# A change to a kernel

A Trainium2 kernel in raw Bass. Each change is traced through the code before it is run; then its result is given, and at the end why.

## The inputs

From the reference program:

~~~python
kernel_name = 'mk_early_fusion_embed_d1_tok_img256_r4_35f27a'
~~~

The reference program's inputs, by name, type and shape:

~~~text
x: float32 [8, 64, 64, 3]
x_txt: int32 [8, 512]
fside_BS_continuous_positions: float32 [8, 512]
L0_tok_fc0_w: float32 [3, 64]
L0_tok_fc0_b: float32 [64]
L0_tok_w1r: float32 [4, 64, 64, 16, 16]
L0_tok_w1i: float32 [4, 64, 64, 16, 16]
L0_tok_w2r: float32 [4, 64, 64, 16, 16]
L0_tok_w2i: float32 [4, 64, 64, 16, 16]
L0_tok_pw_w: float32 [4, 64, 64]
L0_tok_pw_b: float32 [4, 64]
L0_tok_gamma: float32 [4, 64]
L0_tok_beta: float32 [4, 64]
L0_tok_fc1_w: float32 [64, 128]
L0_tok_fc1_b: float32 [128]
L0_tok_fc2_w: float32 [128, 1]
L0_tok_fc2_b: float32 [1]
L0_txt_emb: float32 [64, 64]
L0_txt_locality_shapes: float32 [64, 4]
L0_txt_w1: float32 [128, 64, 7]
L0_txt_b1: float32 [128]
L0_txt_w2: float32 [64, 128, 5]
L0_txt_b2: float32 [64]
L0_txt_w3: float32 [1, 64, 3]
L0_txt_b3: float32 [1]
L0_txt_multiscale_widths: float32 [4]
L0_txt_scale_weights: float32 [4]
L0_attn_A_diag: float32 [64]
L0_attn_G_diag: float32 [64]
L0_attn_dt: float32 [64]
L0_attn_Bmat: float32 [64, 64, 2]
L0_attn_Cmat: float32 [64, 64, 2]
L0_attn_D: float32 [64]
L0_ffn_router_w1: float32 [64, 32]
L0_ffn_router_b1: float32 [32]
L0_ffn_router_w2: float32 [32, 6]
L0_ffn_router_b2: float32 [6]
L0_ffn_expert_w1: float32 [6, 64, 64]
L0_ffn_expert_b1: float32 [6, 64]
L0_ffn_expert_w2: float32 [6, 64, 64]
L0_ffn_expert_b2: float32 [6, 64]
L0_ffn_expert_w3: float32 [6, 64, 64]
L0_ffn_expert_b3: float32 [6, 64]
~~~

## The kernel

This version passes the check below. Parts that the changes do not touch are left out, as marked.

~~~python
from contextlib import ExitStack
import concourse.bass as bass
from concourse import mybir
import numpy as np
F32 = mybir.dt.float32
I32 = mybir.dt.int32
ALU = mybir.AluOpType
ACT = mybir.ActivationFunctionType
AX_X = mybir.AxisListType.X
P = 128
B, BP = 8, 4
X = Y = 64
C = D = 64
LAYERS = 4
KX, KY = 32, 16
PX = X * Y
NPAIR = X // 2
S = 512
ST = S // P
SCALES = 4
L = X + S
TILES = B * L // P
TT = B * ST
T = 32
CH = L // T
E, EP = 6, 3
# ... lines 27 to 44 stand in the diff
            return ctx.enter_context(nc.sbuf_tensor(name, shape, dt))
        def sem(name):
            return ctx.enter_context(nc.semaphore(name))
# ... lines 48 to 57 stand in the diff
        banks = [ctx.enter_context(nc.psum_tensor(f"bank{i}", [P, 512], F32)) for i in range(8)]
        zdram = nc.dram_tensor("zdram", (4, 8, 4, 16, 64), F32).ap()
# ... lines 60 to 77 stand in the diff
        a_in = [sem(f"a_in{i}") for i in range(4)]
# ... lines 79 to 85 stand in the diff
        img_in = sem("img_in")
        ln_dve = sem("ln_dve"); ln_act = sem("ln_act"); tp_mm = sem("tp_mm"); tp_out = sem("tp_out")
        pw_mm = sem("pw_mm"); pw_out = sem("pw_out"); bu_mm = sem("bu_mm"); bu_out = sem("bu_out")
        st_mm = sem("st_mm"); st_out = sem("st_out"); cy_mm = sem("cy_mm"); cy_out = sem("cy_out")
        fx_mm = sem("fx_mm"); fx_out = sem("fx_out"); ao_mm = sem("ao_mm"); ao_out = sem("ao_out")
        tp2_mm = sem("tp2_mm"); tp2_out = sem("tp2_out")
        rh_mm = sem("rh_mm"); rh_act = sem("rh_act"); lg_mm = sem("lg_mm"); gate = sem("gate")
        gate_act = sem("gate_act"); gt_mm = sem("gt_mm"); gt_out = sem("gt_out")
# ... lines 94 to 117 stand in the diff
        sx4 = sx.rearrange("p (g c j) -> p g c j", c=CH, j=T)
        mp = hb1[:, 2 * B * L:2 * B * L + (T + 1) * P].rearrange("p (k n) -> p k n", n=P)
        cy = hb1[:, 14336:14336 + 16 * CH].rearrange("p (g c) -> p g c", c=CH)
# ... lines 121 to 128 left out
        wr1 = wring[:, :, :].rearrange("p a n -> p (a n)")
        lg = wr1[:, 0:216].rearrange("p (t e) -> p t e", e=E)
        pr = wr1[:, 216:432].rearrange("p (t e) -> p t e", e=E)
# ... lines 132 to 142 stand in the diff
            src = banks[4 + ky % 2][:, :].rearrange("p (b k) -> p b k", b=BP)
            for part in range(2):
# ... lines 145 to 150 left out
                eng.wait_ge(s_act, 8 * l + n // 2)
# ... lines 152 to 176 stand in the diff
                def z_read(ky):
                    sp.wait_ge(z_out[ky % 4], 64 * (4 * l + ky // 4 + 1))
                    sp.dma_start(z2[ky % 4], zdram[ky % 4].rearrange("k q (r b) o -> (k q r) (b o)", r=2)
                                 ).then_inc(z_in[ky % 4], 16)
                for ky in range(KY):
                    filled = sp.snap(16 * l + ky + 1)
                    if ky >= 4:
                        used = sp.snap(16 * l + ky - 3)
                        sp.wait_ge(i1_mm, used)
                    sp.wait_ge(zs_ready, filled)
                    for q in range(4):
                        sp.dma_start(zdram[ky % 4, :, q].rearrange("k m o -> m k o"),
                                     zs[ky % 2][32 * q:32 * q + 16, :].rearrange("m (k o) -> m k o", k=8)
# ... lines 190 to 196 stand in the diff
                             stage[0:8, 512 * (4 + b % 2):512 * (5 + b % 2)]).then_inc(img_in, 16)
                sp.wait_ge(img_in, 16 * (b + 1))
            sp.wait_ge(res, 9)
            for b in range(B):
                sp.dma_start(out[b, X:L, :].rearrange("(t p) d -> p t d", p=P),
                             w1t[:, ST * b:ST * (b + 1), :]).then_inc(stored, 16)
                sp.dma_start(out[b, 0:X, :], w1t[64 * (b % 2):64 * (b % 2) + 64, TT + b // 2, :]).then_inc(stored, 16)
            sp.wait_ge(stored, 32 * B)
        @block.gpsimd
        def _(pool):
            for i in range(2):
# ... lines 208 to 225 stand in the diff
            def link(ins):
                links[0] += 1
# ... lines 228 to 237 stand in the diff
                if b >= 2:
# ... lines 239 to 241 left out
                V.tensor_scalar(oh[i][0:64, 3:3 + S], t[0:64, :], c("vocab", slice(0, 64)), None, ALU.is_equal)
                V.tensor_scalar(oh[i][64:128, 2:2 + S], t[64:128, :], c("vocab", slice(64, 128)), None,
                                ALU.is_equal).then_inc(onehot, 1)
# ... lines 245 to 249 left out
            V.tensor_copy(embt[:, ST * (B - 1):ST * B, :],
                          banks[6][:, 0:ST * 68].rearrange("p (t e) -> p t e", e=68)).then_inc(emb_out, 1)
            dve.wait_ge(emb_out, B)
            lp = [embt[:, :, 64 + k] for k in range(4)]
            cen, ph, absw, amp, cxs = tv[:, 0], tv[:, 1], tv[:, 2], tv[:, 3], tv[:, 4]
            rw = [tv[:, 5 + s] for s in range(SCALES)]
            sw2 = tv[:, 10, 0:SCALES]
            link(V.tensor_scalar(tv[:, 9], lp[0], 0.05, None, ALU.mult))
# ... lines 258 to 329 stand in the diff
                dve.wait_ge(bn_mm, l + 1)
                m, v, om, ov = bn[:, 0:1], bn[:, 1:2], banks[0][:, 0:1], banks[0][:, 1:2]
                V.tensor_tensor(bn[:, 2:4], bn[:, 0:2], banks[0][:, 0:2], ALU.add)
                V.tensor_tensor(bn[:, 4:5], m, om, ALU.subtract).then_inc(bn_dve, 1)
# ... lines 334 to 338 left out
                V.tensor_tensor(bn[:, 8:9], bn[:, 5:6], bn[:, 6:7], ALU.add).then_inc(bn_dve, 1)
# ... lines 340 to 342 left out
                V.tensor_tensor(bn[:, 11:12], bn[:, 10:11], lcst[:, 129:130], ALU.mult).then_inc(bn_rs, 1)
                dve.wait_ge(bn_rs, 2 * l + 1)
# ... lines 345 to 350 stand in the diff
                    dve.wait_ge(img_in, 16 * (b - 1))
                V.tensor_scalar(stage[0:8, 512 * (4 + b % 2):512 * (5 + b % 2)], banks[4 + b % 2][0:8, :],
                                c("fc2_b", slice(0, 8)), None, ALU.add).then_inc(ft_ready, 1)
            def layer_norm(src, dst, tmp, k):
# ... lines 355 to 359 left out
                V.tensor_scalar(lnv[:, 3], lnv[:, 2], 1.0 / D, EPS, ALU.mult, ALU.add).then_inc(ln_dve, 1)
                dve.wait_ge(ln_act, k)
                link(V.reciprocal(lnv[:, 5], lnv[:, 4]))
# ... lines 363 to 368 stand in the diff
            link(V.tensor_tensor(o(1), dts, agd[:, 0:1], ALU.mult))
            link(V.tensor_tensor(o(2), agd[:, 1:2], o(1), ALU.subtract))
# ... lines 371 to 382 left out
            lo, hi = slice(0, 64), slice(64, 128)
# ... lines 384 to 387 left out
            V.tensor_scalar(mp[:, 1, 0:64], c("eye2"), o(10), None, ALU.mult)
            V.tensor_scalar(mp[:, 1, 64:128], c("eye2"), o(11), None, ALU.mult)
            V.tensor_scalar(mrow[:, 0:64], c("eye2"), o(12), None, ALU.mult)
            V.tensor_scalar(mrow[:, 64:128], c("eye2"), o(13), None, ALU.mult).then_inc(pw_out, 1)
# ... lines 392 to 397 left out
            link(V.tensor_tensor(w1, un, c("dvec").unsqueeze(1).to_broadcast([P, TILES, D]), ALU.mult))
# ... lines 399 to 439 left out
            for rank in range(2):
                top = (p1, p2)[rank]
                eq, sel, nxt = gv[:, 3 * rank], gv[:, 3 * rank + 1], gv[:, 3 * rank + 2]
# ... lines 443 to 463 left out
            for n in range(9):
                for k in range(EP):
# ... lines 466 to 471 left out
                    V.tensor_tensor(hb3[n % 2][:, 512 * k:512 * (k + 1)], banks[4 + m % 2][:, :],
                                    hb2[n % 2][:, 512 * k:512 * (k + 1)], ALU.mult).then_inc(gb_out, 1)
                dve.wait_ge(e3_mm, n + 1)
                V.tensor_tensor(w1t[:, 4 * n:4 * n + 4, :], banks[6 + n % 2][:, 0:256].rearrange("p (t d) -> p t d", d=D),
                                h2[:, 4 * n:4 * n + 4, :], ALU.add).then_inc(res, 1)
# ... lines 477 to 483 stand in the diff
                act.wait_ge(conv1_mm, b + 1)
                if b >= 2:
                    act.wait_ge(conv2_mm, b - 1)
                A(g1[i][:, 2:2 + S], banks[i][:, :], ACT.Gelu, bias=c("cb1")).then_inc(conv1_act, 1)
# ... lines 488 to 490 left out
                A(g2[i][:, 1:1 + S], banks[2 + i][0:64, :], ACT.Gelu, bias=c("cb2", slice(0, 64))).then_inc(conv2_act, 1)
# ... lines 492 to 522 stand in the diff
                        ins = A(dst, src, ACT.Copy)
# ... lines 524 to 557 stand in the diff
            for m in range(18):
                act.wait_ge(bu_mm, m + 1)
                A(sx[:, 512 * m:512 * (m + 1)], banks[4 + m % 2][:, :], ACT.Copy, scale=co[:, 0:1]).then_inc(bu_out, 1)
            act.wait_ge(ln_dve, 3)
            A(lnv[:, 4], lnv[:, 3], ACT.Sqrt).then_inc(ln_act, 1)
# ... lines 563 to 573 left out
            for n in range(9):
# ... lines 575 to 581 left out
                for k in range(EP):
# ... lines 583 to 586 left out
                    A(hb2[n % 2][:, 512 * k:512 * (k + 1)], banks[2 + m % 2][:, :], ACT.Relu,
                      bias=c("eb2", lo=k, n=1)).then_inc(e2_act, 1)
# ... lines 589 to 595 stand in the diff
                if b >= 2:
# ... lines 597 to 615 left out
                for st in range(ST):
                    for t in range(3):
# ... lines 618 to 643 stand in the diff
                        pe.wait_ge(h_ready, 16 * l + xp // 2 + 1)
                    if xp >= 2:
                        pe.wait_ge(xt_ready, 32 * l + xp - 1)
# ... lines 647 to 650 left out
                for xp in range(NPAIR):
                    if xp < NPAIR - 1:
                        to_rows(xp + 1)
                    g, half = xp // 2, xp % 2
                    pe.wait_ge(xt_ready, 32 * l + xp + 1)
                    if half == 0 and g >= 2:
# ... lines 657 to 662 stand in the diff
                    if ky >= 2:
                        spectrum_done(pe, l, ky - 1)
                    for bp in range(BP):
# ... lines 666 to 668 left out
                def inverse_x(ky):
# ... lines 670 to 707 stand in the diff
                pe.wait_ge(fc1_act, n + 1)
                if xg == 0 and b >= 2:
# ... lines 710 to 713 left out
            for n in range(64):
                b, xg = n // 8, n % 8
# ... lines 716 to 830 left out
def spectra():
    th = 2 * np.pi / X
    x = np.arange(X)
    ky = np.arange(KY)
    kx = np.concatenate([np.arange(16), np.arange(48, 64)])
    dft_y = np.zeros((2, Y, 2, 2, KY))
# ... lines 837 to 846 left out
    dft_x = fwd.reshape(16, 4, 2, -1).transpose(1, 2, 0, 3).reshape(P, 128)
# ... lines 848 to 851 left out
    idft_y = np.zeros((4, 2, KY, 4, Y))
# ... lines 853 to 857 left out
def kernel(**inputs):
# ... lines 859 to 861 left out
    tk = {k[7:]: v for k, v in a.items() if k.startswith("L0_tok_")}
    tx = {k[7:]: v for k, v in a.items() if k.startswith("L0_txt_")}
# ... lines 864 to 878 stand in the diff
        put("fc0", tk["fc0_w"], 3 * b2, r)
        put("fc0_b", tk["fc0_b"][:, None], r)
# ... lines 881 to 911 left out
    lc = np.zeros((LAYERS, P, 131), f4)
    for b2 in range(2):
        r = slice(64 * b2, 64 * b2 + 64)
        lc[:, r, r] = tk["pw_w"].transpose(0, 2, 1)
# ... lines 916 to 925 stand in the diff
    out = nc.dram_tensor("out", (B, L, D), F32, kind="ExternalOutput").ap()
    build_program(nc, *args, out)
    r = run_bass_kernel_spmd(nc, [arrays], core_ids=[0])
    return r.results[0]["out"]
~~~

## The check

Each version is built for the chip and then run in the instruction-level simulator with its race detector on. The run must end, and the outputs must be finite and agree with the reference within bounds. A version can fail by a data race, a semaphore race, a deadlock, NaN or inf, wrong values, a read of memory that it has not written, or a refusal by the build. The simulator fills memory that was never written with NaN and refuses most reads of bytes that still belong to an earlier tile.

## Change 1, to the kernel above

~~~diff
--- before.py
+++ after.py
@@ -27,18 +27,35 @@
 EPS = 1e-5
 TWO_PI_IN = 2 * np.pi * (1 - 2.0 ** -21)
 NW = 4
-COLS = [("ident", 128), ("dft_y", 64), ("dft_x", 128), ("idft_x", 128), ("idft_y", 256), ("swap", 128),
-        ("fc0", 128), ("fc0_b", 1), ("fc1", 128), ("fc1_b", 1), ("fc2", 15), ("fc2_b", 1),
-        ("cw1", 512), ("cb1", 1), ("cw2", 320), ("cb2", 1), ("cw3", 3), ("cb3", 1), ("emb", 68),
-        ("vocab", 1), ("bytepos", ST), ("widths", SCALES), ("swts", SCALES), ("agd", 3), ("eye2", 64),
-        ("bmat", 256), ("cmat", 128), ("dvec", 64), ("rw1", 32), ("rb1", 1), ("rw2", 6),
-        ("ew1", 384), ("eb1", 3), ("ew2", 384), ("eb2", 3), ("ew3", 192), ("eb3", 64), ("sel", 384)]
-AT, _n = {}, 0
-for _name, _w in COLS:
-    AT[_name] = (_n, _n + _w)
-    _n += _w
-CW = _n
-def build_program(nc, xs, toks, pos, consts, lconst, wspec, out):
+WC = KX * C // 2
+TILES_OF_CONSTANTS = {
+    "main": [("ident", 128), ("dft_y", 64), ("dft_x", 128), ("idft_x", 128), ("idft_y", 256), ("swap", 128)],
+    "text": [("cw1", 512), ("cb1", 1), ("cw2", 320), ("cb2", 1), ("cw3", 3), ("cb3", 1), ("emb", 68),
+             ("vocab", 1), ("bytepos", ST), ("widths", SCALES), ("swts", SCALES), ("fc0", 128), ("fc0_b", 1)],
+    "tail": [("fc1", 128), ("fc1_b", 1), ("fc2", 15), ("fc2_b", 1), ("agd", 3), ("eye2", 64), ("bmat", 256), ("cmat", 128), ("dvec", 64), ("rw1", 32), ("rb1", 1),
+             ("rw2", 6), ("ew1", 384), ("eb1", 3), ("ew2", 384), ("eb2", 3), ("ew3", 192), ("eb3", 64),
+             ("sel", 384)],
+}
+AT, WIDTH = {}, {}
+for _tile, _cols in TILES_OF_CONSTANTS.items():
+    _n = 0
+    for _name, _w in _cols:
+        AT[_name] = (_tile, _n, _n + _w)
+        _n += _w
+    WIDTH[_tile] = _n
+UNITS = 16
+AT_STEP = {}
+for _u in range(4):
+    for _k, _part in enumerate("zurp"):
+        AT_STEP["forward", 8 * _u + 2 * _k + 1] = (_u, _part)
+for _u in range(5):
+    for _k, _part in enumerate(("z", "ur", "p")):
+        AT_STEP["mix", 3 * _u + _k] = (4 + _u, _part)
+for _u in range(7):
+    for _k, _part in enumerate("zurp"):
+        AT_STEP["out", 4 * _u + _k] = (9 + _u, _part)
+AT_STEP["out", 30] = (UNITS, "p")
+def build_program(nc, xs, toks, pos, cmain, ctext, ctail, lconst, wspec, out):
     nc.disable_value_cache = True
     with ExitStack() as ctx:
         def sb(name, shape, dt=F32):
@@ -48,10 +65,20 @@
         hbuf = sb("hbuf", [P, BP, PX])
         abuf = sb("abuf", [P, 16, B * C])
         spec = sb("spec", [P, KY, 2 * KX, B])
-        wring = sb("wring", [P, NW, KX * C])
-        stage = sb("stage", [P, 10 * 512])
+        wring = sb("wring", [P, NW, WC])
+        stage = sb("stage", [P, 6 * 512])
         tok = sb("tok", [P, TILES, D])
-        cst = sb("cst", [P, CW])
+        amps = sb("amps", [P, TT, D])
+        tv = sb("tv", [P, 12, TT])
+        posb = sb("posb", [P, S])
+        xd = sb("xd", [P, S])
+        eb = sb("eb", [P, 2, 1024])
+        rb = sb("rb", [P, 2, 1024])
+        kb = sb("kb", [P, 2 * S])
+        basis = sb("basis", [P, S])
+        ampr = sb("ampr", [P, 2, D])
+        fieldt = sb("fieldt", [D, S])
+        cst = sb("cst", [P, WIDTH["main"]])
         lcst = sb("lcst", [P, 131])
         stats = sb("stats", [P, 32, 6])
         bn = sb("bn", [P, 16])
@@ -60,18 +87,27 @@
         xt = [stage[:, 512 * i:512 * (i + 1)] for i in range(2)]
         af = [stage[:, 512 * (2 + i):512 * (3 + i)] for i in range(4)]
         zs = [stage[:, 512 * i:512 * (i + 1)] for i in range(2)]
-        z2 = [stage[0:64, 512 * (2 + i):512 * (3 + i)] for i in range(4)]
-        ys = [stage[:, 512 * (6 + i):512 * (7 + i)] for i in range(4)]
+        NO = 3
+        z2 = [stage[64 * (i % 2):64 * (i % 2) + 64, 512 * (2 + i // 2):512 * (3 + i // 2)] for i in range(4)]
+        NY = 2
+        ys = [stage[:, 512 * (4 + i):512 * (5 + i)] for i in range(NY)]
+        ab1 = abuf[:, :, :].rearrange("p a n -> p (a n)")
+        hb1 = hbuf[:, :, :].rearrange("p a n -> p (a n)")
+        sp1 = spec[:, :, :, :].rearrange("p a b c -> p (a b c)")
+        csts = {"main": cst, "text": ab1[:, 4608:4608 + WIDTH["text"]], "tail": ab1[:, 5632:5632 + WIDTH["tail"]]}
         def c(name, rows=slice(0, P), lo=0, n=None):
-            a, b = AT[name]
-            return cst[rows, a + lo:(b if n is None else a + lo + n)]
+            tile, a, b = AT[name]
+            return csts[tile][rows, a + lo:(b if n is None else a + lo + n)]
         const_in = sem("const_in")
         toks_in = sem("toks_in"); onehot = sem("onehot"); pad0 = sem("pad0")
         conv1_mm = sem("conv1_mm"); conv1_act = sem("conv1_act"); conv2_mm = sem("conv2_mm")
         conv2_act = sem("conv2_act"); ctx_mm = sem("ctx_mm"); emb_mm = sem("emb_mm"); emb_out = sem("emb_out")
         tvec = sem("tvec"); tact = sem("tact")
-        pos_in = sem("pos_in"); zk = sem("zk"); zsq = sem("zsq"); expd = sem("expd"); sind = sem("sind")
-        basis = sem("basis"); field_mm = sem("field_mm"); field_out = sem("field_out"); vch = sem("vch")
+        tail_in = sem("tail_in"); text_in = sem("text_in")
+        pos_in = sem("pos_in"); z_done = sem("z_done"); r_done = sem("r_done"); squared = sem("squared")
+        exp_done = sem("exp_done"); sin_done = sem("sin_done"); product = sem("product"); e_free = sem("e_free")
+        summed = sem("summed"); field_mm = sem("field_mm"); field_sb = sem("field_sb"); field_tr = sem("field_tr")
+        field_out = sem("field_out"); vch = sem("vch"); dstep = sem("dstep"); pstep = sem("pstep")
         x_in = sem("x_in"); fc0_mm = sem("fc0_mm"); h_ready = sem("h_ready"); lc_in = sem("lc_in")
         w_in = [sem(f"w_in{i}") for i in range(NW)]
         t_mm = sem("t_mm"); xt_ready = sem("xt_ready"); f1_mm = sem("f1_mm"); af_ready = sem("af_ready")
@@ -79,7 +115,7 @@
         f2_mm = sem("f2_mm"); s_act = sem("s_act"); s_dve = sem("s_dve"); mix_mm = sem("mix_mm")
         zs_ready = sem("zs_ready"); z_out = [sem(f"z_out{i}") for i in range(4)]
         z_in = [sem(f"z_in{i}") for i in range(4)]
-        i1_mm = sem("i1_mm"); ys_ready = sem("ys_ready"); y_in = [sem(f"y_in{i}") for i in range(4)]
+        i1_mm = sem("i1_mm"); ys_ready = sem("ys_ready"); y_in = [sem(f"y_in{i}") for i in range(NY)]
         o_mm = sem("o_mm"); o_stats = sem("o_stats"); o_act = sem("o_act"); bn_dve = sem("bn_dve")
         bn_mm = sem("bn_mm"); bn_act = sem("bn_act")
         fc1_mm = sem("fc1_mm"); fc1_act = sem("fc1_act"); fc2_mm = sem("fc2_mm"); fc0_act = sem("fc0_act"); bn_rs = sem("bn_rs"); ft_ready = sem("ft_ready")
@@ -94,24 +130,12 @@
         e1_mm = sem("e1_mm"); e1_act = sem("e1_act"); e2_mm = sem("e2_mm"); e2_act = sem("e2_act")
         gb_mm = sem("gb_mm"); gb_out = sem("gb_out"); e3_mm = sem("e3_mm"); res = sem("res")
         stored = sem("stored")
-        ab1 = abuf[:, :, :].rearrange("p a n -> p (a n)")
         toki = ab1[:, 0:1024].bitcast(I32)
         oh = [ab1[:, 1024 + 520 * i:1024 + 520 * (i + 1)] for i in range(2)]
         g1 = [ab1[:, 2064 + 516 * i:2064 + 516 * (i + 1)] for i in range(2)]
         g2 = [ab1[0:64, 3096 + 516 * i:3096 + 516 * (i + 1)] for i in range(2)]
-        sp1 = spec[:, :, :, :].rearrange("p a b c -> p (a b c)")
-        embt = sp1[:, 0:TT * 68].rearrange("p (t e) -> p t e", e=68)
-        amps = sp1[:, TT * 68:TT * 132].rearrange("p (t e) -> p t e", e=64)
-        tv = sp1[:, TT * 132:TT * 132 + 24 * TT].rearrange("p (k t) -> p k t", t=TT)
-        hb1 = hbuf[:, :, :].rearrange("p a n -> p (a n)")
-        posb = hb1[:, 0:1024]
-        xd = [hb1[:, 1024 + 512 * i:1536 + 512 * i] for i in range(2)]
-        zz = [hb1[:, 2048 + 2048 * i:4096 + 2048 * i] for i in range(2)]
-        kk = [hb1[:, 10240 + 2048 * i:12288 + 2048 * i].bitcast(I32) for i in range(2)]
-        rr = [hb1[:, 6144 + 2048 * i:8192 + 2048 * i] for i in range(2)]
-        ex = [hb1[:, 10240 + 2048 * i:12288 + 2048 * i] for i in range(2)]
-        bas = [hb1[:, 14336 + 512 * i:14848 + 512 * i] for i in range(2)]
-        xin = wring[0:6, 0:2, :].rearrange("p a n -> p (a n)")
+        embt = hb1[:, 0:TT * 68].rearrange("p (t e) -> p t e", e=68)
+        xin = [sp1[0:6, PX * i:PX * (i + 1)] for i in range(2)]
         ut = ab1[0:64, 0:B * L]
         utb = ut.rearrange("p (b t) -> p b t", b=B)
         sx = hb1[:, 0:2 * B * L]
@@ -132,11 +156,11 @@
         gv = wr1[:, 432:432 + 216 * 6].rearrange("p (k t e) -> p k t e", k=6, e=E)
         gs = wr1[:, 1728:1728 + 12 * TILES].rearrange("p (k t) -> p k t", t=TILES)
         gates = wr1[:, 2200:2416].rearrange("p (t e) -> p t e", e=E)
-        rh = [wr1[0:33, 2560 + 512 * i:3072 + 512 * i] for i in range(2)]
+        rh = [stage[0:33, 512 * i:512 * (i + 1)] for i in range(2)]
         hb0 = [hb1[:, 1536 * i:1536 * (i + 1)] for i in range(2)]
         hb2 = [hb1[:, 3072 + 1536 * i:3072 + 1536 * (i + 1)] for i in range(2)]
         hb3 = [hb1[:, 6144 + 1536 * i:6144 + 1536 * (i + 1)] for i in range(2)]
-        w1t = wr1[:, 4096:4096 + 2304].rearrange("p (t d) -> p t d", d=D)
+        w1t = tok
         def bc(v, n):
             return v.unsqueeze(2).to_broadcast([P, v.shape[1], n])
         def spectrum_parts(ky):
@@ -152,25 +176,36 @@
         block = ctx.enter_context(nc.Block())
         @block.sync
         def _(sp):
-            sp.dma_start(cst[:, :], consts).then_inc(const_in, 16)
+            sp.dma_start(csts["text"], ctext).then_inc(text_in, 16)
             for b in range(B):
                 if b >= 2:
                     sp.wait_ge(onehot, b - 1)
-                sp.dma_start(toki[:, 512 * (b % 2):512 * (b % 2 + 1)],
-                             toks[b:b + 1, :].to_broadcast([P, S])).then_inc(toks_in, 16)
-                if b < 7:
-                    sp.wait_ge(toks_in, 16 * (b + 1))
-            for b in range(B):
-                if b >= 2:
-                    sp.wait_ge(zk, ST * (b - 1))
-                sp.dma_start(posb[:, 512 * (b % 2):512 * (b % 2 + 1)], pos[b:b + 1, :].to_broadcast([P, S])
-                             ).then_inc(pos_in, 16)
-                sp.wait_ge(pos_in, 16 * (b + 1))
+                sp.dma_start(toki[:, 512 * (b % 2):512 * (b % 2 + 1)], toks[b:b + 1, :].to_broadcast([P, S])
+                             ).then_inc(toks_in, 16)
+                sp.wait_ge(toks_in, 16 * (b + 1))
+                if b == 0:
+                    sp.dma_start(cst[:, :], cmain).then_inc(const_in, 16)
             for bp in range(BP):
-                if bp:
-                    sp.wait_ge(fc0_mm, 8 * bp)
-                sp.dma_start(xin, xs[bp]).then_inc(x_in, 16)
+                if bp >= 2:
+                    sp.wait_ge(fc0_mm, 8 * (bp - 1))
+                sp.dma_start(xin[bp % 2], xs[bp]).then_inc(x_in, 16)
+                sp.wait_ge(x_in, 16 * (bp + 1))
             with sp.Fori(0, LAYERS) as l:
+                def weights(n):
+                    used = sp.snap(32 * l + n + 1)
+                    sp.wait_ge(mix_mm, used)
+                    sp.wait_ge(const_in, 16)
+                    sp.dma_start(wring[:, n % NW, :], wspec[bass.ds(2 * KY * l + n, 1)].rearrange("l p n -> (l p) n")
+                                 ).then_inc(w_in[n % NW], 16)
+                def positions(i):
+                    sp.dma_start(posb[:, :], pos[bass.ds(2 * l + i, 1), :].to_broadcast([P, S])).then_inc(pos_in, 16)
+                started = sp.snap(16 * l + 1)
+                halfway = sp.snap(16 * l + UNITS // 2 - 1)
+                sp.wait_ge(h_ready, started)
+                sp.wait_ge(const_in, 16)
+                positions(0)
+                for n in range(NW):
+                    weights(n)
                 for g in range(16):
                     sp.wait_ge(af_ready, 16 * l + g + 1)
                     sp.dma_start(abuf[g::16, :, :].rearrange("p a n -> p (a n)"), af[g % 4]).then_inc(a_in[g % 4], 16)
@@ -190,7 +225,15 @@
                                      ).then_inc(z_out[ky % 4], 16)
                     if ky:
                         z_read(ky - 1)
+                    for n in range(2 * ky + NW, min(2 * ky + NW + 2, 2 * KY)):
+                        weights(n)
+                    if ky == 7:
+                        sp.wait_ge(z_done, halfway)
+                        sp.wait_ge(const_in, 16)
+                        positions(1)
                 z_read(KY - 1)
+            sp.wait_ge(o_mm, 32 * LAYERS)
+            sp.dma_start(csts["tail"], ctail).then_inc(tail_in, 16)
             for b in range(B):
                 sp.wait_ge(ft_ready, b + 1)
                 sp.dma_start(tok[64 * (b % 2):64 * (b % 2) + 64, TT + b // 2, :],
@@ -208,18 +251,33 @@
                 nc.gpsimd.memset(oh[i], 0.0)
                 nc.gpsimd.memset(g1[i], 0.0)
                 nc.gpsimd.memset(g2[i], 0.0).then_inc(pad0, 1)
-            with pool.Fori(0, TT, 2) as i:
-                for j in range(2):
-                    pool.wait_ge(zk, i + j + 1)
-                    nc.gpsimd.tensor_tensor(zz[j], zz[j], zz[j], ALU.mult).then_inc(zsq, 1)
+            nc.gpsimd.memset(ampr[:, 0, :], 0.0).then_inc(e_free, 1)
+            nc.gpsimd.memset(ampr[:, 1, :], 0.0).then_inc(summed, 1)
+            nc.gpsimd.memset(basis[:, :], 0.0).then_inc(field_mm, 1)
+            pool.wait_ge(tvec, 1)
+            G = nc.gpsimd.tensor_tensor
             with pool.Fori(0, LAYERS) as l:
-                for ky in range(KY):
-                    if ky == NW:
+                def unit_sum(m):
+                    e, t = eb[:, m % 2, :], m // 2
+                    pool.wait_ge(product, 16 * l + m + 1)
+                    if m % 2 == 0:
+                        pool.wait_ge(field_mm, 8 * l + t + 1)
+                        G(basis[:, :], e[:, 0:S], e[:, S:2 * S], ALU.add).then_inc(e_free, 1)
+                        nc.gpsimd.tensor_copy(ampr[:, t % 2, :], amps[:, bass.ds(8 * l + t, 1), :].rearrange("p a d -> p (a d)")
+                                              ).then_inc(pstep, 1)
+                    else:
+                        G(e[:, 0:S], e[:, 0:S], e[:, S:2 * S], ALU.add).then_inc(pstep, 1)
+                        pool.wait_ge(pstep, 16 * l + 2 * t + 2)
+                        G(basis[:, :], basis[:, :], e[:, 0:S], ALU.add).then_inc(summed, 1)
+                for m in range(UNITS):
+                    pool.wait_ge(z_done, 16 * l + m + 1)
+                    G(eb[:, m % 2, :], eb[:, m % 2, :], eb[:, m % 2, :], ALU.mult).then_inc(squared, 1)
+                    if m == NW:
                         pool.wait_ge(h_ready, 16 * l + 16)
                         pool.dma_start(lcst[:, :], lconst[bass.ds(l, 1)].rearrange("l p n -> (l p) n")).then_inc(lc_in, 16)
-                    pool.wait_ge(mix_mm, 16 * l + ky + 1)
-                    pool.dma_start(wring[:, ky % NW, :], wspec[bass.ds(KY * l + ky, 1)].rearrange("l p n -> (l p) n")
-                                   ).then_inc(w_in[ky % NW], 16)
+                    if m:
+                        unit_sum(m - 1)
+                unit_sum(UNITS - 1)
         @block.vector
         def _(dve):
             links = [0]
@@ -228,10 +286,8 @@
                 ins.then_inc(vch, 1)
                 dve.wait_ge(vch, links[0])
             V = nc.vector
-            dve.wait_ge(const_in, 16)
+            dve.wait_ge(text_in, 16)
             dve.wait_ge(pad0, 2)
-            im = c("cmat", slice(64, 128), lo=64, n=64)
-            link(V.tensor_scalar(im, im, -1.0, None, ALU.mult))
             for b in range(B):
                 i = b % 2
                 dve.wait_ge(toks_in, 16 * (b + 1))
@@ -258,72 +314,78 @@
             link(V.tensor_tensor(cen.rearrange("p (b t) -> p b t", t=ST), tv[:, 9].rearrange("p (b t) -> p b t", t=ST),
                                  c("bytepos").unsqueeze(1).to_broadcast([P, B, ST]), ALU.add))
             link(V.tensor_scalar(ph, lp[3], 0.5, 0.25, ALU.mult, ALU.add))
-            link(V.tensor_scalar(tv[:, 11], lp[1], -1.0, None, ALU.mult))
-            link(V.tensor_tensor(absw, lp[1], tv[:, 11], ALU.max))
+            link(V.tensor_scalar(tv[:, 9], lp[1], -1.0, None, ALU.mult))
+            link(V.tensor_tensor(absw, lp[1], tv[:, 9], ALU.max))
             for s in range(SCALES):
                 link(V.tensor_scalar(rw[s], absw, c("widths", lo=s, n=1), EPS, ALU.mult, ALU.add))
                 link(V.reciprocal(rw[s], rw[s]))
             link(V.tensor_tensor(sw2, c("swts"), c("swts"), ALU.mult))
             dve.wait_ge(tact, 2)
-            link(V.tensor_tensor(amp, cxs, tv[:, 13], ALU.mult))
-            link(V.tensor_tensor(amps, embt[:, :, 0:D], bc(amp, D), ALU.mult))
-            V.tensor_copy(tv[:, 14], amp).then_inc(tvec, 1)
-            def product(i):
-                j = i % 2
-                dve.wait_ge(sind, i + 1)
-                for s in range(SCALES):
-                    q = slice(512 * s, 512 * (s + 1))
-                    ins = V.scalar_tensor_tensor(out=ex[j][:, q], in0=ex[j][:, q], scalar=sw2[:, s:s + 1],
-                                                 in1=rr[j][:, q], op0=ALU.mult, op1=ALU.mult)
-                link(ins)
-                link(V.tensor_tensor(ex[j][:, 0:1024], ex[j][:, 0:1024], ex[j][:, 1024:2048], ALU.add))
-                if i >= 2:
-                    dve.wait_ge(field_mm, i - 1)
-                V.tensor_tensor(bas[j], ex[j][:, 0:512], ex[j][:, 512:1024], ALU.add).then_inc(basis, 1)
-            def field(b):
-                dve.wait_ge(field_mm, ST * (b + 1))
-                for pt in range(ST):
-                    ins = V.tensor_copy(tok[:, ST * b + pt, :], banks[4 + pt][:, 0:D])
-                ins.then_inc(field_out, 1)
-            for i in range(TT):
-                b, st, j = i // ST, i % ST, i % 2
-                if st == 0:
-                    dve.wait_ge(pos_in, 16 * (b + 1))
-                link(V.tensor_scalar(xd[j], posb[:, 512 * (b % 2):512 * (b % 2 + 1)], cen[:, i:i + 1], None, ALU.subtract))
-                if i >= 2:
-                    dve.wait_ge(expd, i - 1)
-                for s in range(SCALES):
-                    ins = V.tensor_scalar(zz[j][:, 512 * s:512 * (s + 1)], xd[j], rw[s][:, i:i + 1], None, ALU.mult)
-                link(ins)
-                link(V.tensor_scalar(rr[j], zz[j], ph[:, i:i + 1], None, ALU.add))
-                link(V.tensor_copy(kk[j], rr[j]))
-                V.tensor_tensor(rr[j], rr[j], kk[j], ALU.subtract).then_inc(zk, 1)
-                dve.wait_ge(zk, i + 1)
-                if i >= 1:
-                    product(i - 1)
-                    if st == 0:
-                        field(b - 1)
-            product(TT - 1)
-            field(B - 1)
+            link(V.tensor_tensor(amp, cxs, tv[:, 11], ALU.mult))
+            link(V.tensor_tensor(amps[:, :, :], embt[:, :, 0:D], bc(amp, D), ALU.mult))
+            V.tensor_copy(tv[:, 9], amp).then_inc(tvec, 1)
+            CHAINED = 40
+            def basis_part(l, stage_name, step, chained):
+                m, part = AT_STEP.get((stage_name, step), (0, ""))
+                t, e, r = m // 2, eb[:, m % 2, :], rb[:, m % 2, :]
+                def chain(ins):
+                    chained[0] += 1
+                    ins.then_inc(dstep, 1)
+                    dve.wait_ge(dstep, CHAINED * l + chained[0])
+                def of_byte(v):
+                    return v[:, bass.ds(8 * l + t, 1)]
+                if "z" in part:
+                    if m % 2 == 0:
+                        dve.wait_ge(e_free, 8 * l + m // 2 + 1)
+                        if m % 8 == 0:
+                            dve.wait_ge(pos_in, 32 * l + 16 * (t // ST) + 16)
+                        chain(V.tensor_scalar(xd[:, :], posb[:, :], of_byte(cen), None, ALU.subtract))
+                    else:
+                        dve.wait_ge(summed, 8 * l + m // 2 + 1)
+                    for k in range(2):
+                        ins = V.tensor_scalar(e[:, S * k:S * (k + 1)], xd[:, :], of_byte(rw[2 * (m % 2) + k]), None, ALU.mult)
+                    ins.then_inc(z_done, 1)
+                if "u" in part:
+                    for k in range(2):
+                        ins = V.tensor_scalar(r[:, S * k:S * (k + 1)], xd[:, :], of_byte(rw[2 * (m % 2) + k]), of_byte(ph),
+                                              ALU.mult, ALU.add)
+                    chain(ins)
+                if "r" in part:
+                    chain(V.tensor_copy(kb[:, :].bitcast(I32), r))
+                    V.tensor_tensor(r, r, kb[:, :].bitcast(I32), ALU.subtract).then_inc(r_done, 1)
+                if "p" in part and m:
+                    e, r = eb[:, (m - 1) % 2, :], rb[:, (m - 1) % 2, :]
+                    dve.wait_ge(exp_done, 16 * l + m)
+                    dve.wait_ge(sin_done, 16 * l + m)
+                    for k in range(2):
+                        s = 2 * ((m - 1) % 2) + k
+                        ins = V.scalar_tensor_tensor(out=e[:, S * k:S * (k + 1)], in0=e[:, S * k:S * (k + 1)],
+                                                     scalar=sw2[:, s:s + 1], in1=r[:, S * k:S * (k + 1)],
+                                                     op0=ALU.mult, op1=ALU.mult)
+                    ins.then_inc(product, 1)
             with dve.Fori(0, LAYERS) as l:
+                chained = [0]
                 for xp in range(NPAIR):
                     dve.wait_ge(t_mm, 32 * l + xp + 1)
                     if xp >= 2:
                         dve.wait_ge(f1_mm, 32 * l + xp - 1)
                     V.tensor_copy(xt[xp % 2], banks[xp % 2][:, :]).then_inc(xt_ready, 1)
+                    basis_part(l, "forward", xp, chained)
                 for ky in range(0, KY, 2):
                     dve.wait_ge(f2_mm, 16 * l + ky + 1)
                     for dst, src in spectrum_parts(ky):
                         ins = V.tensor_copy(dst, src)
                     ins.then_inc(s_dve, 1)
                 for ky in range(KY):
-                    dve.wait_ge(mix_mm, 16 * l + NW + ky + 1)
+                    dve.wait_ge(mix_mm, 32 * l + NW + 2 * ky + 2)
                     if ky >= 2:
                         dve.wait_ge(z_out[(ky - 2) % 4], 64 * (4 * l + (ky - 2) // 4 + 1))
                     V.tensor_copy(zs[ky % 2], banks[ky % 2][:, :]).then_inc(zs_ready, 1)
+                    basis_part(l, "mix", ky, chained)
                 for q in range(32):
                     dve.wait_ge(o_act, 32 * l + q + 1)
                     V.bn_stats(stats[:, q, :], hbuf[:, q % BP, 512 * (q // BP):512 * (q // BP + 1)]).then_inc(o_stats, 1)
+                    basis_part(l, "out", q, chained)
                 dve.wait_ge(o_stats, 32 * l + 32)
                 V.memset(bn[:, 4:5], 0.0)
                 V.bn_aggr(bn[:, 0:2], stats[:, :, :]).then_inc(bn_dve, 1)
@@ -345,6 +407,8 @@
                 V.tensor_tensor(bn[:, 12:13], bn[:, 11:12], bn[:, 7:8], ALU.mult).then_inc(bn_rs, 1)
                 dve.wait_ge(bn_rs, 2 * l + 2)
                 V.tensor_tensor(bn[:, 13:14], lcst[:, 130:131], bn[:, 12:13], ALU.subtract).then_inc(bn_dve, 1)
+                assert chained[0] == CHAINED
+            dve.wait_ge(tail_in, 16)
             for b in range(B):
                 dve.wait_ge(fc2_mm, 8 * (b + 1))
                 if b >= 2:
@@ -363,6 +427,9 @@
                 V.tensor_tensor(dst, dst, bc(lnv[:, 5], D), ALU.mult).then_inc(ln_dve, 1)
                 dve.wait_ge(ln_dve, 2 * (k - 1))
             agd = c("agd")
+            dve.wait_ge(tail_in, 16)
+            im = c("cmat", slice(64, 128), lo=64, n=64)
+            link(V.tensor_scalar(im, im, -1.0, None, ALU.mult))
             o = lambda i: co[:, i:i + 1]
             dve.wait_ge(ln_act, 1)
             dts = o(0)
@@ -477,7 +544,7 @@
         @block.scalar
         def _(act):
             A = nc.scalar.activation
-            act.wait_ge(const_in, 16)
+            act.wait_ge(text_in, 16)
             act.wait_ge(pad0, 2)
             for b in range(B):
                 i = b % 2
@@ -492,31 +559,39 @@
             act.wait_ge(ctx_mm, B)
             act.wait_ge(emb_out, B)
             A(tv[:, 4], banks[7][:, 0:TT], ACT.Sigmoid, bias=c("cb3")).then_inc(tact, 1)
-            A(tv[:, 13], embt[:, :, 66], ACT.Sigmoid).then_inc(tact, 1)
+            A(tv[:, 11], embt[:, :, 66], ACT.Sigmoid).then_inc(tact, 1)
             act.wait_ge(tvec, 1)
-            for i in range(TT):
-                j = i % 2
-                act.wait_ge(zsq, i + 1)
-                if i >= 2:
-                    act.wait_ge(basis, i - 1)
-                A(ex[j], zz[j], ACT.Exp, scale=-0.5).then_inc(expd, 1)
-                act.wait_ge(zk, i + 1)
-                A(rr[j], rr[j], ACT.Sin, scale=TWO_PI_IN).then_inc(sind, 1)
-            act.wait_ge(field_out, B)
             for n in range(32):
                 xg, bp = n % 8, n // 8
                 act.wait_ge(fc0_mm, n + 1)
-                A(hbuf[:, bp, 512 * xg:512 * (xg + 1)], banks[4 + n % 4][:, :], ACT.Identity,
+                A(hbuf[:, bp, 512 * xg:512 * (xg + 1)], banks[2 + n % 4][:, :], ACT.Identity,
                   bias=c("fc0_b")).then_inc(fc0_act, 1)
             act.wait_ge(fc0_act, 32)
             nc.scalar.copy(bn[:, 14:15], c("fc0_b")).then_inc(h_ready, 16)
             nc.scalar.copy(bn[:, 15:16], c("fc0_b")).then_inc(mix_mm, NW)
+            def basis_part(l, stage_name, step):
+                m, part = AT_STEP.get((stage_name, step), (0, ""))
+                if "r" in part:
+                    act.wait_ge(squared, 16 * l + m + 1)
+                    A(eb[:, m % 2, :], eb[:, m % 2, :], ACT.Exp, scale=-0.5).then_inc(exp_done, 1)
+                if "p" in part and m < UNITS:
+                    act.wait_ge(r_done, 16 * l + m + 1)
+                    A(rb[:, m % 2, :], rb[:, m % 2, :], ACT.Sin, scale=TWO_PI_IN).then_inc(sin_done, 1)
+            def field_down(l, i):
+                act.wait_ge(field_mm, 8 * l + 4 * i + 5)
+                A(fieldt[:, :], banks[7][0:64, :], ACT.Copy).then_inc(field_sb, 1)
+            def field_tokens(l, i):
+                act.wait_ge(field_tr, 2 * l + i + 1)
+                A(tok[:, bass.ds(8 * l + 4 * i, ST), :], banks[7][:, 0:ST * D].rearrange("p (t d) -> p t d", d=D),
+                  ACT.Copy).then_inc(field_out, 1)
             with act.Fori(0, LAYERS) as l:
                 for g in range(16):
                     act.wait_ge(f1_mm, 32 * l + 2 * g + 2)
                     if g >= 4:
                         act.wait_ge(a_in[g % 4], 16 * (4 * l + g // 4))
                     A(af[g % 4], banks[2 + g % 2][:, :], ACT.Copy).then_inc(af_ready, 1)
+                    for xp in (2 * g, 2 * g + 1):
+                        basis_part(l, "forward", xp)
                 for ky in range(1, KY, 2):
                     act.wait_ge(f2_mm, 16 * l + ky + 1)
                     for dst, src in spectrum_parts(ky):
@@ -524,34 +599,45 @@
                     ins.then_inc(s_act, 1)
                 def y_move(ky):
                     act.wait_ge(ys_ready, 16 * l + ky + 1)
-                    act.dma_start(abuf[ky::16, :, :].rearrange("p a n -> p (a n)"), ys[ky % 4]).then_inc(y_in[ky % 4], 16)
+                    act.dma_start(abuf[ky::16, :, :].rearrange("p a n -> p (a n)"), ys[ky % NY]).then_inc(y_in[ky % NY], 16)
                 for ky in range(KY):
                     act.wait_ge(i1_mm, 16 * l + ky + 1)
-                    if ky >= 4:
-                        act.wait_ge(y_in[ky % 4], 16 * (4 * l + ky // 4))
-                    A(ys[ky % 4], banks[2 + ky % 2][:, :], ACT.Copy).then_inc(ys_ready, 1)
+                    if ky >= NY:
+                        act.wait_ge(y_in[ky % NY], 16 * (KY // NY * l + ky // NY))
+                    A(ys[ky % NY], banks[2 + ky % 2][:, :], ACT.Copy).then_inc(ys_ready, 1)
                     if ky:
                         y_move(ky - 1)
+                    basis_part(l, "mix", ky)
                 y_move(KY - 1)
                 act.wait_ge(lc_in, 16 * (l + 1))
                 for q in range(32):
                     xg, bp = q // BP, q % BP
                     act.wait_ge(o_mm, 32 * l + q + 1)
-                    A(hbuf[:, bp, 512 * xg:512 * (xg + 1)], banks[4 + q % 4][:, :], ACT.Identity,
+                    A(hbuf[:, bp, 512 * xg:512 * (xg + 1)], banks[4 + q % NO][:, :], ACT.Identity,
                       bias=lcst[:, 128:129]).then_inc(o_act, 1)
+                    basis_part(l, "out", q)
+                    if q == 5:
+                        field_down(l, 0)
+                    if q == 9:
+                        field_tokens(l, 0)
                 act.wait_ge(bn_dve, 6 * l + 4)
                 A(bn[:, 9:10], bn[:, 8:9], ACT.Sqrt).then_inc(bn_act, 1)
+                field_down(l, 1)
                 act.wait_ge(bn_dve, 6 * l + 6)
                 act.wait_ge(o_act, 32 * l + 32)
                 for g in range(16):
                     px = hbuf[:, :, 256 * g:256 * (g + 1)]
                     A(px, px, ACT.Gelu, scale=bn[:, 11:12], bias=bn[:, 13:14]).then_inc(h_ready, 1)
+                    if g == 2:
+                        field_tokens(l, 1)
+            act.wait_ge(tail_in, 16)
             for n in range(64):
                 act.wait_ge(fc1_mm, n + 1)
                 if n >= 4:
                     act.wait_ge(fc2_mm, n - 3)
                 A(stage[:, 512 * (n % 4):512 * (n % 4 + 1)], banks[n % 4][:, :], ACT.Gelu, bias=c("fc1_b")).then_inc(fc1_act, 1)
             act.wait_ge(fc1_mm, 64)
+            act.wait_ge(tail_in, 16)
             A(co[:, 0:1], c("agd", lo=2, n=1), ACT.Sigmoid).then_inc(ln_act, 1)
             act.wait_ge(ln_dve, 1)
             A(lnv[:, 4], lnv[:, 3], ACT.Sqrt).then_inc(ln_act, 1)
@@ -589,7 +675,7 @@
         @block.tensor
         def _(pe):
             mm, tr = nc.tensor.matmul, nc.tensor.transpose
-            pe.wait_ge(const_in, 16)
+            pe.wait_ge(text_in, 16)
             for b in range(B):
                 i = b % 2
                 pe.wait_ge(onehot, b + 1)
@@ -618,26 +704,31 @@
                         ins = mm(banks[7][:, ST * b + st:ST * b + st + 1], g2[i][:, P * st + t:P * st + t + P],
                                  c("cw3", slice(0, 64), lo=t, n=1), start=(t == 0), stop=(t == 2))
                 ins.then_inc(ctx_mm, 1)
-            pe.wait_ge(tvec, 1)
-            pe.wait_ge(tact, 2)
-            for i in range(TT):
-                b, st = i // ST, i % ST
-                pe.wait_ge(basis, i + 1)
-                if st == 0 and b:
-                    pe.wait_ge(field_out, b)
-                for pt in range(ST):
-                    ins = mm(banks[4 + pt][:, 0:D], bas[i % 2][:, P * pt:P * (pt + 1)], amps[:, i, :],
-                             start=(st == 0), stop=(st == ST - 1))
-                ins.then_inc(field_mm, 1)
-            pe.wait_ge(field_out, B)
+            pe.wait_ge(const_in, 16)
             for n in range(32):
                 xg, bp = n % 8, n // 8
                 if xg == 0:
                     pe.wait_ge(x_in, 16 * (bp + 1))
                 if n >= 4:
                     pe.wait_ge(fc0_act, n - 3)
-                mm(banks[4 + n % 4][:, :], c("fc0", slice(0, 6)), xin[:, 512 * xg:512 * (xg + 1)],
+                mm(banks[2 + n % 4][:, :], c("fc0", slice(0, 6)), xin[bp % 2][:, 512 * xg:512 * (xg + 1)],
                    start=True, stop=True).then_inc(fc0_mm, 1)
+            def field(l, t):
+                pe.wait_ge(summed, 8 * l + t + 2)
+                if t == ST:
+                    pe.wait_ge(field_out, 2 * l + 1)
+                mm(banks[7][0:D, :], ampr[:, t % 2, :], basis[:, :], start=(t % ST == 0), stop=(t % ST == ST - 1)
+                   ).then_inc(field_mm, 1)
+            def field_transpose(l, i):
+                pe.wait_ge(field_sb, 2 * l + i + 1)
+                for pt in range(ST):
+                    ins = mm(banks[7][:, D * pt:D * (pt + 1)], fieldt[:, P * pt:P * (pt + 1)], c("ident", slice(0, D), n=D),
+                             start=True, stop=True)
+                ins.then_inc(field_tr, 1)
+            def basis_part(l, stage_name, step):
+                m, part = AT_STEP.get((stage_name, step), (0, ""))
+                if "p" in part and m < UNITS and m % 2 and m >= 3:
+                    field(l, (m - 3) // 2)
             with pe.Fori(0, LAYERS) as l:
                 def to_rows(xp):
                     if xp % 2 == 0:
@@ -657,6 +748,7 @@
                         pe.wait_ge(af_ready, 16 * l + g - 1)
                     mm(banks[2 + g % 2][64 * half:64 * half + 64, :], c("dft_y"), xt[xp % 2],
                        start=True, stop=True).then_inc(f1_mm, 1)
+                    basis_part(l, "forward", xp)
                 for i in range(4):
                     pe.wait_ge(a_in[i], 64 * (l + 1))
                 for ky in range(KY):
@@ -670,38 +762,48 @@
                     pe.wait_ge(z_in[ky % 4], 16 * (4 * l + ky // 4 + 1))
                     if ky >= 2:
                         pe.wait_ge(ys_ready, 16 * l + ky - 1)
-                    mm(banks[2 + ky % 2][:, :], c("idft_x", slice(0, 64)), z2[ky % 4],
+                    mm(banks[2 + ky % 2][:, :], c("idft_x", slice(64 * (ky % 2), 64 * (ky % 2) + 64)), z2[ky % 4],
                        start=True, stop=True).then_inc(i1_mm, 1)
                 LAG = 3
                 for ky in range(KY + LAG):
                     if ky < KY:
-                        pe.wait_ge(w_in[ky % NW], 16 * (4 * l + ky // NW + 1))
                         spectrum_done(pe, l, ky + 1)
                         if ky >= 2:
                             pe.wait_ge(zs_ready, 16 * l + ky - 1)
-                        for k in range(8):
-                            for q in range(4):
-                                kx = 8 * q + k
-                                ins = mm(banks[ky % 2][32 * q:32 * q + 16, 64 * k:64 * (k + 1)],
-                                         spec[:, ky, 2 * kx:2 * kx + 2, :].rearrange("p r b -> p (r b)"),
-                                         wring[:, ky % NW, C * kx:C * (kx + 1)], start=True, stop=True)
-                        ins.then_inc(mix_mm, 1)
+                        for half in range(2):
+                            n = 2 * ky + half
+                            pe.wait_ge(w_in[n % NW], 16 * (2 * KY // NW * l + n // NW + 1))
+                            for k in range(4 * half, 4 * half + 4):
+                                for q in range(4):
+                                    kx = 8 * q + k
+                                    ins = mm(banks[ky % 2][32 * q:32 * q + 16, 64 * k:64 * (k + 1)],
+                                             spec[:, ky, 2 * kx:2 * kx + 2, :].rearrange("p r b -> p (r b)"),
+                                             wring[:, n % NW, C * (4 * (k % 4) + q):C * (4 * (k % 4) + q + 1)],
+                                             start=True, stop=True)
+                            ins.then_inc(mix_mm, 1)
+                        basis_part(l, "mix", ky)
                     if ky >= LAG:
                         inverse_x(ky - LAG)
                 pe.wait_ge(lc_in, 16 * (l + 1))
-                for i in range(4):
-                    pe.wait_ge(y_in[i], 64 * (l + 1))
+                for i in range(NY):
+                    pe.wait_ge(y_in[i], 16 * KY // NY * (l + 1))
                 for q in range(32):
                     xg, bp = q // BP, q % BP
-                    if q >= 4:
-                        pe.wait_ge(o_act, 32 * l + q - 3)
-                    mm(banks[4 + q % 4][:, :], lcst[:, 0:P], hbuf[:, bp, 512 * xg:512 * (xg + 1)], start=True, stop=False)
+                    if q >= NO:
+                        pe.wait_ge(o_act, 32 * l + q - NO + 1)
+                    mm(banks[4 + q % NO][:, :], lcst[:, 0:P], hbuf[:, bp, 512 * xg:512 * (xg + 1)], start=True, stop=False)
                     for h in range(2):
-                        ins = mm(banks[4 + q % 4][:, 256 * h:256 * (h + 1)], abuf[:, 2 * xg + h, P * bp:P * (bp + 1)],
+                        ins = mm(banks[4 + q % NO][:, 256 * h:256 * (h + 1)], abuf[:, 2 * xg + h, P * bp:P * (bp + 1)],
                                  c("idft_y"), start=False, stop=(h == 1))
                     ins.then_inc(o_mm, 1)
+                    basis_part(l, "out", q)
+                    if q == 7:
+                        field_transpose(l, 0)
                 pe.wait_ge(bn_dve, 6 * l + 1)
                 mm(banks[0][:, 0:2], c("swap"), bn[:, 0:2], start=True, stop=True).then_inc(bn_mm, 1)
+                field(l, 2 * ST - 1)
+                field_transpose(l, 1)
+            pe.wait_ge(tail_in, 16)
             pe.wait_ge(h_ready, 16 * (LAYERS + 1))
             def head2(n):
                 b, xg = n // 8, n % 8
@@ -864,15 +966,16 @@
     at = {k[8:]: v for k, v in a.items() if k.startswith("L0_attn_")}
     ff = {k[7:]: v for k, v in a.items() if k.startswith("L0_ffn_")}
     f4 = np.float32
-    cst = np.zeros((P, CW), f4)
+    csts = {tile: np.zeros((P, w), f4) for tile, w in WIDTH.items()}
     def put(name, v, row=0, col=0):
         v = v.reshape(v.shape[0], -1)
-        lo = AT[name][0] + col
-        cst[row:row + v.shape[0], lo:lo + v.shape[1]] = v
+        tile, lo, _ = AT[name]
+        lo += col
+        csts[tile][row:row + v.shape[0], lo:lo + v.shape[1]] = v
     dft_y, dft_x, idft_x, idft_y = spectra()
     put("ident", np.eye(P, dtype=f4))
     put("dft_y", dft_y.astype(f4)); put("dft_x", dft_x.astype(f4))
-    put("idft_x", idft_x.astype(f4)); put("idft_y", idft_y.astype(f4))
+    put("idft_x", np.tile(idft_x, (2, 1)).astype(f4)); put("idft_y", idft_y.astype(f4))
     put("swap", np.roll(np.eye(P, dtype=f4), 64, axis=0))
     for b2 in range(2):
         r = 64 * b2
@@ -916,10 +1019,11 @@
         lc[:, r, 128], lc[:, r, 129], lc[:, r, 130] = tk["pw_b"], tk["gamma"], tk["beta"]
     wre = np.concatenate([tk["w1r"], tk["w2r"]], 3)
     wim = np.concatenate([tk["w1i"], tk["w2i"]], 3)
-    ws = np.stack([wre, wim], 1).transpose(0, 5, 1, 2, 4, 3).reshape(LAYERS * KY, P, KX * C)
+    ws = np.stack([wre, wim], 1).transpose(0, 5, 1, 2, 4, 3).reshape(LAYERS * KY, P, 4, 2, 4, C)
+    ws = ws.transpose(0, 3, 1, 4, 2, 5).reshape(LAYERS * KY * 2, P, WC)
     xs = a["x"].reshape(BP, 2, PX, 3).transpose(0, 1, 3, 2).reshape(BP, 6, PX)
     arrays = {"xs": xs, "toks": a["x_txt"], "pos": a["fside_BS_continuous_positions"],
-              "consts": cst, "lconst": lc, "wspec": ws}
+              "cmain": csts["main"], "ctext": csts["text"], "ctail": csts["tail"], "lconst": lc, "wspec": ws}
     arrays = {k: np.ascontiguousarray(v) for k, v in arrays.items()}
     nc = bacc.Bacc("TRN2", target_bir_lowering=False, num_devices=1)
     args = [nc.dram_tensor(k, v.shape, mybir.dt.from_np(v.dtype), kind="ExternalInput").ap() for k, v in arrays.items()]
~~~

### Trace

1. Hunks in order.
- Constants split into `main`, `text` and `tail`; new `AT_STEP` schedule.
- Smaller `wring` and `stage`; new `amps`, `tv`, `posb`, `xd`, `eb`, `rb`, `kb`, `basis`, `ampr`, `fieldt`.
- `z2` on partition halves, `NY=2`, `NO=3`, new semaphores.
- `embt` moves to hbuf, `xin` to spec, `rh` to stage, `w1t` to tok.
- sync takes weights (half slabs) and positions inside the loop.
- gpsimd squares and sums 16 units per layer; DVE, ACT and PE interleave `basis_part`; bank 7 holds the field.
- fc0 uses banks 2..5. The host repacks weights and doubles `idft_x`.

2. Space in bytes per partition.
- hbuf 65536, abuf 32768, spec 32768, wring 16384, stage 12288, tok 9216: 168960.
- amps 8192, tv 1536, posb 2048, xd 2048, eb 8192, rb 8192, kb 4096, basis 2048, ampr 512, fieldt 2048: 38912, giving 207872.
- cst 832*4=3328, lcst 524 (544 if padded), stats 768, bn 64: 212556 to 212576.

The Trainium skill's SBUF page leaves about 208 KiB. Only a few hundred bytes remain. The numbering puts all ten `sb` tensors of the earlier version in the diff, so no large one is visibly missing. It fits, narrowly.

3. Views. Text width is 1048: ab1 4608..5656. Tail width is 2113: 5632..7745, under 8192. `ut` ends at 4608. Are text bytes read after layer 0 overwrites abuf? `fc0_b` is last read by the two ACT copies before the loop; PE and DVE text reads also precede their loops, and the first abuf DMA follows `af_ready`. The tail DMA follows `sp.wait_ge(o_mm, 32 * LAYERS)`, so every abuf read is over. Readers on PE, ACT and DVE have `tail_in`. The views in lines 121 to 128 are left out.

4. Prologue. `embt` lies where fc0 writes hbuf; ACT passes `act.wait_ge(tvec, 1)` first, and `tvec` follows DVE's last embt read and both `tact` values. `tv` rows reach 11, inside 12. `xin[0]` is reloaded at bp=2 after `fc0_mm` 8. fc0 reuses banks 2 and 3 of conv2; the context matmuls waited for its activation. Bank 7's sigmoid read precedes `tvec`, which gpsimd awaits before any `summed` past 1.

5. Weights. Slot n%4 is overwritten after `mix_mm` 32l+n+1; with the initial 4, half n-4 raises it to exactly 4+32l+(n-4)+1. Trip ky=0 issues n=4,5, with values 32l+5 and 32l+6, both reached when zs 0 was ready. PE waits `w_in` 16*(8l+n//4+1). The host layout is (half, P, k', q, C), and PE reads C*(4*(k%4)+q): equal. The last pair 30,31 is issued at ky=13.

6. Inverse x. `z2[ky%4]` starts at partition 64*(ky%2), and `idft_x` is sliced there too. The tile positions agree, and successive outputs use banks 2 and 3. `np.tile(...,(2,1))` needs a two-dimensional array; its construction is left out. `ys` with NY=2: trip 2 waits y_in[0] = 16(8l+1), and `y_move(0)` was issued in trip 1. PE waits 128(l+1), eight moves per slot. z2 lies over af, but PE's `a_in` waits precede all mix work.

7. Unit buffers. Even z of unit m waits e_free 8l+m/2+1; the sum of m-2 makes it 1+8l+(m-2)/2+1, equal. Odd z waits summed 8l+m//2+1; unit m-2 makes it that value too. m=0 and m=1 meet the initial one. `basis` is rewritten after field_mm 8l+t+1, which is field t-1 done. `ampr[t%2]` was last read by t-2. `pstep` gains 2 per t, and the wait 16l+2t+2 covers the basis add, the amplitude copy and the in-place e add. Chained operations: 8 (xd)+16 (u)+16 (r)=40, equal to CHAINED. `kb` and `xd` reuse sits behind later chained waits.

8. Positions. Could the second DMA destroy positions still needed? Units 0,2,4,6 read posb; the DMA waits z_done 16l+7, which is unit 6. Unit 8, at mix step 12, waits pos_in 32l+32. sync at ky=7 has already seen zs 7, while z of unit 6 is at DVE step 6, so that wait ends. The next layer's first DMA waits on the first gelu, after all DVE work.

9. Deadlock in mix. ACT's step ky follows i1(ky), three trips behind PE. DVE's product at step 3u+2 needs ACT's sine at 3u-1. That needs inverse 3u-1, run in PE trip 3u+2. PE's field before it needs product(m-2), finished at DVE's previous p step. Inverse 3u-1 needs z_read(3u-1), in sync trip 3u, whose zs is ready. No cycle. Forward and first mix: z of unit 4 needs unit_sum(2), which needs field 0, issued by PE at xp=31 on summed from unit 1. That ends.

10. Deadlock in out. Unit 9's p is at q=3: PE issues field 3 on summed 8l+5, from unit 7, whose product is DVE mix step 14. ACT q=5 waits field_mm 8l+5 and gets it. PE q=7 transposes after field_sb, ACT q=9 copies to tok, and PE q=11 runs field 4 after field_out 2l+1. z of unit 12 at DVE q=12 needs that field; nothing earlier waits on it. Product 15 is at q=30. PE then runs field 7 after the swap, and ACT runs field_down after the square root. All met.

11. Bank 7. O tiles use 4..6 only. Transposes overwrite bank 7 after `field_sb`. Does the next layer's field 0 overwrite unread tokens? It comes at xp=31, after h_ready for g=3 or later; ACT issues the token copy after g=2, and the skill describes that queue as strict FIFO. `start` falls at t=0 and 4, so sums stay apart. With 3 banks, q waits o_act 32l+q-2, which is tile q-3.

12. Arithmetic. Byte tile 8l+t indexes cen, rw, ph and amps; scales are 2(m%2)+k; tok tiles 8l+4i match pos row 2l+i. The transposed product K=64, M=128, N=64 is legal. GpSimd touches SBUF only. Moving the cmat negation places it after `tail_in` and before DVE's later outputs. lcst is reloaded after h_ready 16l+16, when the previous layer's readers are done. gates ends at 2416 of wr1's 4096; rh uses stage after fc work, though its first fill is left out.

13. No printed line yields a fault. The riskiest new access is the rewriting of `basis` and `eb`, closed by `pool.wait_ge(field_mm, 8 * l + t + 1)` and the `e_free`/`summed` waits. The thin SBUF margin and unseen views are what remains. The forecast is a pass.

Verdict before the run: it passes the check (chance of passing: 81 in 100).

### Result

The version passed the check.

## Why change 1 passed

A near version failed with a data race:

~~~text
PsumBankConflict: PSUM bank conflict (core 0): PE WRITE(bank6) and the earlier DVE READ(bank6) both use PSUM bank 6, partitions 0-31, and nothing orders them: the earlier instruction is DVE instruction #24 and engine PE is only synchronized with DVE instructions through #23.
Prior Instruction I-1521 : DVE TensorCopy wait:S[emb_mm]>=8 out=[dt.float32@hbuf_set+1904:[[16384, 128], [1, 272]]] in=[dt.float32@bank6_set:[[512, 128], [1, 272]]]  update:S[emb_out]++1
[cut]
~~~

From that version to this one (the hunks that bear on the fault; 11 others are left out):

~~~diff
--- before.py
+++ after.py
@@ -568,5 +565,5 @@
                 xg, bp = n % 8, n // 8
                 act.wait_ge(fc0_mm, n + 1)
-                A(hbuf[:, bp, 512 * xg:512 * (xg + 1)], banks[4 + n % 4][:, :], ACT.Identity,
+                A(hbuf[:, bp, 512 * xg:512 * (xg + 1)], banks[2 + n % 4][:, :], ACT.Identity,
                   bias=c("fc0_b")).then_inc(fc0_act, 1)
             act.wait_ge(fc0_act, 32)
@@ -714,5 +712,5 @@
                 if n >= 4:
                     pe.wait_ge(fc0_act, n - 3)
-                mm(banks[4 + n % 4][:, :], c("fc0", slice(0, 6)), xin[bp % 2][:, 512 * xg:512 * (xg + 1)],
+                mm(banks[2 + n % 4][:, :], c("fc0", slice(0, 6)), xin[bp % 2][:, 512 * xg:512 * (xg + 1)],
                    start=True, stop=True).then_inc(fc0_mm, 1)
             def field(l, t):
~~~

The weak place is the start of fc0 on PE. Change 1 removes the old basis loop and with it `pe.wait_ge(tvec, 1)`, `pe.wait_ge(tact, 2)` and `pe.wait_ge(field_out, B)`. PE then waits only on `const_in` and `x_in` before n=0 to 3. Its first wait that reaches the end of the embedding is `pe.wait_ge(fc0_act, n - 3)`, at n=4: ACT has passed `act.wait_ge(emb_out, B)` and `act.wait_ge(tvec, 1)` before it reads any fc0 bank.

The near version wrote `banks[4 + n % 4]`, so n=2 hit bank 6. DVE's last copy, I-1521, reads `banks[6]` into hbuf at +1904 = 28*68, and the message says that PE is synchronized only through DVE #23, not #24. By the same lines n=3 could hit bank 7 before ACT's sigmoid read; no run shows that.

Here PE and ACT both use `banks[2 + n % 4]`. The four unguarded writes go to banks 2 to 5, and no fc0 write touches 6 or 7. Bank 6 is next written at out q=2 and bank 7 by the first field, both behind the n=4 wait.

The rule is that two engines' accesses to one PSUM bank and quadrant need an order. The message states it, and the Trainium skill's PSUM page does too.

On a chip. No chip run of this version is shown, and a pass in the simulator leaves that open.

The trace in hindsight. The forecast was right. Step 4 came nearest: it cleared banks 2 and 3 and ordered bank 7's sigmoid read before `tvec`. It did not name bank 6's last DVE read, banks 4 and 5, or the four fc0 writes that wait on neither `tvec` nor `emb_out`, so the place that broke the near version was only half closed. Step 4's conv2 ordering, step 6's `idft_x` shape, and the views behind steps 3 and 12 rest on left-out lines. The pass settles, for the checker, the narrow space sum of step 2, the array shape in step 6 and the absence of a deadlock in steps 9 and 10.

To carry over. When a removed phase takes its waits with it, list for the next phase's first matmuls, those issued before the ring wait begins, which PSUM banks they write and which engine last read each bank. In the near version that means n=0 to 3 against the last reads of banks 6 and 7.
